# A change to a kernel

A Trainium2 kernel in Tile for eight cores. Each change is traced through the code before it is run; then its result is given, and at the end why.

## The inputs

From the reference program:

~~~python
kernel_name = 'mk_adj_resnorm_d4_adj_r2_ae16e1'
~~~

The reference program's inputs, by name, type and shape, before any split over the cores:

~~~text
x: bfloat16 [16, 512, 128]
adj: bfloat16 [512, 512]
L0_gnn_alpha_train: bfloat16 [512]
L0_gnn_w: bfloat16 [128, 128]
L0_gnn_d: bfloat16 [128]
L0_gnn_fc_in_w: bfloat16 [128, 128]
L0_gnn_fc_in_b: bfloat16 [128]
L1_gnn_W1: bfloat16 [256, 128]
L1_gnn_b1: bfloat16 [256]
L1_gnn_g1: bfloat16 [256]
L1_gnn_be1: bfloat16 [256]
L1_gnn_W2: bfloat16 [128, 256]
L1_gnn_b2: bfloat16 [128]
L1_gnn_g2: bfloat16 [128]
L1_gnn_be2: bfloat16 [128]
L2_gnn_W: bfloat16 [128, 384]
L3_gnn_W: bfloat16 [128, 128]
L3_gnn_a: bfloat16 [256, 1]
~~~

## The kernel

This version passes the check below.

~~~python
from math import comb
import concourse.bass as bass
from concourse import mybir
F32 = mybir.dt.float32
BF = mybir.dt.bfloat16
AF = mybir.ActivationFunctionType
ALU = mybir.AluOpType
AX = mybir.AxisListType
ET = mybir.EngineType
GROUPS = [list(range(8))]
DT = 0.125
EPS = 1e-5
def input_shard_spec():
    return {"x": (("core_a", "core_b", "hbm"), None, None)}
def kernel(tc, ins, outs):
    nc = tc.nc
    out = outs[0]
    x, adj = ins["x"], ins["adj"]
    V, S, P, T, D = nc.vector, nc.scalar, nc.gpsimd, nc.tensor, nc.sync
    with (
        tc.tile_pool(name="sb", bufs=1) as sb,
        tc.tile_pool(name="wk", bufs=2) as wk,
        tc.tile_pool(name="ps", bufs=1, space=bass.MemoryType.PSUM) as ps,
    ):
        ms = tc.manual_schedule(engines={ET.PE, ET.Activation, ET.DVE})
        ms.__enter__()
        def bank(tag, shape, dt=F32):
            return ps.tile(shape, dt, name="p" + tag, tag=tag)
        def blk(tile_, t, u):
            return tile_[:, t].rearrange("p (q u) -> p q u", u=4)[:, :, u]
        idf = sb.tile([128, 128], F32, name="idf")
        P.memset(idf[:], 0.0)
        P.affine_select(out=idf[:], in_=idf[:], compare_op=ALU.not_equal, fill=1.0, base=0,
                        pattern=[[-1, 128]], channel_multiplier=1)
        vv = sb.tile([128, 4, 128], BF, name="vv")
        bpad = sb.tile([128, 3, 128], BF, name="bpad")
        ctab = sb.tile([128, 8, 9], F32, name="ctab")
        va = sb.tile([128, 2, 4, 4, 33], BF, name="va")
        wh = sb.tile([128, 2, 4, 129], BF, name="wh")
        P.memset(ctab[:], 0.0)
        for k in range(8):
            for p in range(8 - k):
                P.memset(ctab[:, k, p:p + 1], DT * comb(k + p, k) + (1.0 if k == 0 and p == 0 else 0.0))
            P.memset(ctab[:, k, 8:9], float(comb(8, k)))
        hm = sb.tile([128, 4], BF, name="hm")
        P.memset(hm[:], 0.0)
        for h in range(4):
            P.memset(hm[32 * h:32 * h + 32, h:h + 1], 1.0)
        P.memset(vv[:], 0.0)
        P.memset(vv[:, :, 0:1], 1.0)
        P.memset(bpad[:], 0.0)
        P.memset(va[:, :, :, :, 32:33], 1.0)
        P.memset(wh[:, :, :, 128:129], 1.0)
        A_sb = sb.tile([128, 4, 512], BF, name="A_sb")
        x_sb = sb.tile([128, 2, 4, 128], BF, name="x_sb")
        w_sb = sb.tile([128, 128], BF, name="w_sb")
        fc_sb = sb.tile([128, 128], BF, name="fc_sb")
        al_sb = sb.tile([128, 4], BF, name="al_sb")
        d_sb = sb.tile([128, 1], F32, name="d_sb")
        d_bf = sb.tile([128, 1], BF, name="d_bf")
        fb_sb = sb.tile([128, 1], BF, name="fb_sb")
        W1_sb = sb.tile([128, 2, 128], BF, name="W1_sb")
        W2_sb = sb.tile([128, 256], BF, name="W2_sb")
        gb_bf = sb.tile([128, 6], BF, name="gb_bf")
        qkv_sb = sb.tile([128, 384], BF, name="qkv_sb")
        W3_sb = sb.tile([128, 128], BF, name="W3_sb")
        a3_sb = sb.tile([128, 2], BF, name="a3_sb")
        adjv = adj.rearrange("(p t) j -> p t j", t=4)
        D.dma_start(out=w_sb[:], in_=ins["L0_gnn_w"][:, :])
        S.dma_start(out=al_sb[:], in_=ins["L0_gnn_alpha_train"].rearrange("(p t) -> p t", t=4))
        S.dma_start(out=d_bf[:], in_=ins["L0_gnn_d"].rearrange("(p o) -> p o", o=1))
        D.dma_start(out=A_sb[:, 0:2], in_=adjv[:, 0:2])
        S.dma_start(out=A_sb[:, 2:4], in_=adjv[:, 2:4])
        D.dma_start(out=fc_sb[:], in_=ins["L0_gnn_fc_in_w"][:, :])
        D.dma_start(out=x_sb[:], in_=x.rearrange("b (p t) d -> p b t d", t=4))
        D.dma_start(out=fb_sb[:], in_=ins["L0_gnn_fc_in_b"].rearrange("(p o) -> p o", o=1))
        D.dma_start(out=W1_sb[:], in_=ins["L1_gnn_W1"].rearrange("(f p) d -> p f d", p=128))
        D.dma_start(out=W2_sb[:], in_=ins["L1_gnn_W2"][:, :])
        D.dma_start(out=W3_sb[:], in_=ins["L3_gnn_W"][:, :])
        D.dma_start(out=qkv_sb[:], in_=ins["L2_gnn_W"][:, :])
        D.dma_start(out=gb_bf[:, 0:2], in_=ins["L1_gnn_g1"].rearrange("(f p) -> p f", p=128))
        D.dma_start(out=gb_bf[:, 2:4], in_=ins["L1_gnn_be1"].rearrange("(f p) -> p f", p=128))
        D.dma_start(out=gb_bf[:, 4:5], in_=ins["L1_gnn_g2"].rearrange("(p o) -> p o", o=1))
        D.dma_start(out=gb_bf[:, 5:6], in_=ins["L1_gnn_be2"].rearrange("(p o) -> p o", o=1))
        D.dma_start(out=a3_sb[:], in_=ins["L3_gnn_a"].rearrange("(c p) o -> p (c o)", p=128))
        S.preload_act_table_set("natural_log_exp_and_others")
        def gather(dst, src, pattern="R p f -> S p R f"):
            with tc.collective(replica_groups=GROUPS, shared_outs=[dst], sems=1) as cc:
                inc = cc.remote_dma_broadcast_einops(dst, src, remote_sem=cc.sems[0], repeat=pattern)
                cc.wait_inc(cc.sems[0], inc, acquire=[dst])
        def mm(o, lhsT, rhs, start, stop):
            T.matmul(o, lhsT=lhsT, rhs=rhs, start=start, stop=stop, skip_group_check=True)
        def warm(dst, n, cols=512):
            for _ in range(n):
                T.matmul(dst[:, 0:cols], lhsT=zw[:, 0:128], rhs=zw[:, 0:cols], start=True, stop=True)
        def gather(dst, src, pattern="R p f -> S p R f"):
            with tc.collective(replica_groups=GROUPS, shared_outs=[dst], sems=1) as cc:
                inc = cc.remote_dma_broadcast_einops(dst, src, remote_sem=cc.sems[0], repeat=pattern)
                cc.wait_inc(cc.sems[0], inc, acquire=[dst])
        def mm(o, lhsT, rhs, start, stop):
            T.matmul(o, lhsT=lhsT, rhs=rhs, start=start, stop=stop, skip_group_check=True)
        def warm(dst, n, cols=512):
            for _ in range(n):
                T.matmul(dst[:, 0:cols], lhsT=zw[:, 0:128], rhs=zw[:, 0:cols], start=True, stop=True)
        pid = nc.vector.partition_id()
        zw = sb.tile([128, 512], BF, name="zw")
        V.memset(zw[:], 0.0)
        pwc = bank("A2", [128, 2, 512])
        warm(pwc[:, 0], 6)
        ones = sb.tile([128, 128], BF, name="ones")
        V.memset(ones[:], 1.0)
        eps = sb.tile([128, 1], F32, name="eps")
        V.memset(eps[:], EPS)
        idb = sb.tile([128, 128], BF, name="idb")
        V.tensor_copy(out=idb[:], in_=idf[:])
        F = sb.tile([128, 7, 128], F32, name="F")
        Rb = sb.tile([128, 9, 128], BF, name="Rb")
        cen = Rb[:, 8]
        V.tensor_scalar(out=F[:, 0], in0=idf[:], scalar1=-1.0 / 128, scalar2=None, op0=ALU.add)
        V.tensor_copy(out=cen, in_=F[:, 0])
        i875 = sb.tile([128, 128], F32, name="i875")
        V.tensor_scalar(out=i875[:], in0=idf[:], scalar1=1.0 - DT, scalar2=None, op0=ALU.mult)
        s_c = sb.tile([128, 4], F32, name="s_c")
        ns_c = sb.tile([128, 4], F32, name="ns_c")
        S.activation(out=s_c[:], in_=al_sb[:], func=AF.Exp, scale=-1.0)
        V.tensor_scalar(out=s_c[:], in0=s_c[:], scalar1=1.0, scalar2=2.0 / DT, op0=ALU.add, op1=ALU.mult)
        V.reciprocal(out=s_c[:], in_=s_c[:])
        V.tensor_scalar(out=ns_c[:], in0=s_c[:], scalar1=-1.0, scalar2=None, op0=ALU.mult)
        V.tensor_scalar(out=d_sb[:], in0=d_bf[:], scalar1=0.0, scalar2=1.0, op0=ALU.max, op1=ALU.min)
        wT = sb.tile([128, 128], F32, name="wT")
        wdT = sb.tile([128, 128], F32, name="wdT")
        pw = bank("s0", [128, 128], BF)
        T.transpose(pw[:], w_sb[:], idb[:])
        warm(pwc[:, 0], 2)
        V.tensor_copy(out=wT[:], in_=pw[:])
        V.tensor_scalar(out=wdT[:], in0=pw[:], scalar1=d_sb[:], scalar2=DT, op0=ALU.mult, op1=ALU.mult)
        W1f = sb.tile([128, 128], F32, name="W1f")
        mm(pwc[:, 1, 0:128], wT[:], wdT[:], True, False)
        mm(pwc[:, 1, 0:128], idf[:], i875[:], False, True)
        M_sb = sb.tile([128, 4, 512], BF, name="M_sb")
        MT = sb.tile([128, 4, 512], BF, name="MT")
        AT = sb.tile([128, 4, 512], BF, name="AT")
        pat = bank("A1", [128, 4, 4, 128], BF)
        pm0 = bank("A0", [128, 2, 4, 256], BF)
        pmt = [bank("s0", [128, 4, 128], BF)[:], bank("s1", [128, 4, 128], BF)[:], pm0[:, 0, :, 0:128], pm0[:, 1, :, 0:128]]
        def mscale(t, eng):
            if eng == "v":
                V.tensor_scalar(out=M_sb[:, t], in0=A_sb[:, t], scalar1=s_c[:, t:t + 1], scalar2=None, op0=ALU.mult)
            else:
                S.activation(out=M_sb[:, t], in_=A_sb[:, t], func=AF.Copy, scale=s_c[:, t:t + 1])
        def mdiag(t):
            dg = blk(M_sb, t, t)
            V.scalar_tensor_tensor(out=dg, in0=idb[:], scalar=ns_c[:, t:t + 1], in1=dg, op0=ALU.mult, op1=ALU.add)
        def atr(t):
            for mt in range(4):
                T.transpose(pat[:, t, mt], blk(A_sb, t, mt), idb[:])
        def mtr(t):
            for mt in range(4):
                T.transpose(pmt[t][:, mt], blk(M_sb, t, mt), idb[:])
        def mtev(t, eng):
            eng(out=MT[:, :, t * 128:(t + 1) * 128], in_=pmt[t])
        mscale(3, "s")
        S.copy(out=W1f[:], in_=pwc[:, 1, 0:128])
        for t in range(3):
            mscale(t, "v")
            mdiag(t)
        mdiag(3)
        atr(0)
        mtr(0)
        atr(1)
        mm(pwc[:, 0, 0:128], W1f[:], F[:, 0], True, False)
        mm(pwc[:, 0, 128:256], W1f[:], W1f[:], False, True)
        mtr(1)
        atr(2)
        mtr(2)
        atr(3)
        mtr(3)
        mtev(0, S.copy)
        mtev(1, S.copy)
        S.copy(out=F[:, 1:3], in_=pwc[:, 0, 0:256].rearrange("p (a b) -> p a b", a=2))
        mtev(2, V.tensor_copy)
        mtev(3, V.tensor_copy)
        mtb = sb.tile([128, 4, 64], BF, name="mtb")
        V.tensor_copy(out=mtb[:], in_=MT[:, :, bass.ds(pid * 64, 64)])
        mm(pwc[:, 1, 0:384], F[:, 2], F[:, 0:3], True, True)
        S.copy(out=F[:, 3:6], in_=pwc[:, 1, 0:384].rearrange("p (a b) -> p a b", a=3))
        ck = sb.tile([128, 9], F32, name="ck")
        V.tensor_copy(out=ck[:], in_=ctab[:, bass.ds(pid, 1), :].rearrange("p a c -> p (a c)"))
        cidk = sb.tile([128, 8, 128], BF, name="cidk")
        for p in range(8):
            V.tensor_scalar(out=cidk[:, p], in0=idb[:], scalar1=ck[:, p:p + 1], scalar2=None, op0=ALU.mult)
        c2 = sb.tile([128, 4, 64], BF, name="c2")
        c3 = sb.tile([128, 4, 64], BF, name="c3")
        c2all = sb.tile([128, 8, 256], BF, name="c2all")
        c3all = sb.tile([128, 4, 8, 64], BF, name="c3all")
        xT = sb.tile([128, 2, 4, 128], BF, name="xT")
        def mpow(src, dst, tag):
            pc = bank(tag, [128, 4, 64])
            for mt in range(4):
                for kt in range(4):
                    mm(pc[:, mt], blk(M_sb, kt, mt), src[:, kt], kt == 0, kt == 3)
            V.tensor_copy(out=dst[:], in_=pc[:])
        mpow(mtb, c2, "s0")
        gather(c2all[:], c2[:].rearrange("p a b -> p (a b)"))
        px = bank("s1", [128, 2, 4, 128], BF)
        for b in range(2):
            for t in range(4):
                T.transpose(px[:, b, t], x_sb[:, b, t], idb[:])
        V.tensor_copy(out=xT[:], in_=px[:])
        mm(pwc[:, 0, 0:256], F[:, 5], F[:, 0:2], True, False)
        mm(pwc[:, 0, 256:512], F[:, 5], F[:, 3:5], False, True)
        S.copy(out=F[:, 6], in_=pwc[:, 0, 0:128])
        for p, sl in ((1, 1), (2, 3), (3, 4)):
            V.tensor_copy(out=Rb[:, 8 - p], in_=F[:, sl])
        mpow(c2, c3, "s1")
        gather(c3all[:], c3[:], "R p m c -> S p m R c")
        M2T = c2all[:].rearrange("p r (m c) -> p r m c", m=4)
        M3T = c3all[:].rearrange("p m r c -> p m (r c)")
        mm(pwc[:, 1, 0:128], F[:, 5], F[:, 6], True, True)
        for q in range(4):
            (S.copy if q % 2 else V.tensor_copy)(out=Rb[:, 4 - q], in_=pwc[:, 0, q * 128:(q + 1) * 128])
        V.tensor_copy(out=Rb[:, 0], in_=pwc[:, 1, 0:128])
        fck = sb.tile([128, 128], BF, name="fck")
        fbk = sb.tile([128, 1], BF, name="fbk")
        rsel = sb.tile([128, 128], BF, name="rsel")
        V.tensor_scalar(out=fck[:], in0=fc_sb[:], scalar1=ck[:, 8:9], scalar2=None, op0=ALU.mult)
        V.tensor_scalar(out=fbk[:], in0=fb_sb[:], scalar1=ck[:, 8:9], scalar2=None, op0=ALU.mult)
        V.tensor_copy(out=rsel[:], in_=Rb[:, bass.ds(pid, 1), :].rearrange("p a c -> p (a c)"))
        MxT = sb.tile([128, 2, 4, 128], BF, name="MxT")
        M2xT = sb.tile([128, 2, 4, 128], BF, name="M2xT")
        def mx(b):
            pm = bank("s%d" % b, [128, 512])
            for mt in range(4):
                mm(pm[:], x_sb[:, b, mt], MT[:, mt], mt == 0, mt == 3)
            S.copy(out=MxT[:, b].rearrange("p a b -> p (a b)"), in_=pm[:])
        mx(0)
        pg = bank("A0", [128, 2, 512])
        for p in range(8):
            mm(pg[:, 0, 0:128], cidk[:, p], Rb[:, 8 - p], p == 0, False)
        mm(pg[:, 0, 0:128], fck[:], rsel[:], False, False)
        mm(pg[:, 0, 128:129], rsel[:], fbk[:], False, True)
        mm(pg[:, 1, 0:128], fc_sb[:], cen, True, False)
        mm(pg[:, 1, 128:129], cen, fb_sb[:], False, True)
        gk = sb.tile([128, 130], BF, name="gk")
        g8 = sb.tile([128, 130], BF, name="g8")
        gall = sb.tile([128, 8, 130], BF, name="gall")
        V.tensor_copy(out=gk[:, 0:129], in_=pg[:, 0, 0:129])
        V.memset(gk[:, 129:130], 0.0)
        gather(gall[:], gk[:])
        V.tensor_copy(out=g8[:, 0:129], in_=pg[:, 1, 0:129])
        mx(1)
        for t in range(4):
            S.copy(out=AT[:, :, t * 128:(t + 1) * 128], in_=pat[:, t])
        rsum = sb.tile([128, 4], F32, name="rsum")
        dgs = sb.tile([128, 4], F32, name="dgs")
        junk = sb.tile([128, 4, 128], F32, name="junk")
        for t in range(4):
            V.tensor_reduce(out=rsum[:, t:t + 1], in_=A_sb[:, t], axis=AX.X, op=ALU.add)
            P.tensor_tensor(out=junk[:, t], in0=blk(A_sb, t, t), in1=idf[:], op=ALU.mult)
        V.scalar_tensor_tensor(out=vv[:, :, 1], in0=rsum[:], scalar=-1.0, in1=s_c[:], op0=ALU.add, op1=ALU.mult)
        for b in range(2):
            pm = bank("s%d" % b, [128, 512])
            for mt in range(4):
                mm(pm[:], x_sb[:, b, mt], M2T[:, :, mt], mt == 0, mt == 3)
            if b:
                V.tensor_copy(out=M2xT[:, b].rearrange("p a b -> p (a b)"), in_=pm[:])
            else:
                S.copy(out=M2xT[:, b].rearrange("p a b -> p (a b)"), in_=pm[:])
        pv_ = bank("A0", [128, 2, 512])
        for t in range(4):
            for mt in range(4):
                mm(pv_[:, 0, t:t + 1], MT[:, mt, t * 128:(t + 1) * 128], vv[:, mt, 1:2], mt == 0, mt == 3)
        for mt in range(4):
            for kt in range(4):
                mm(pv_[:, 1, mt:mt + 1], blk(A_sb, kt, mt), ones[:, 0:1], kt == 0, kt == 3)
        V.tensor_copy(out=vv[:, :, 2], in_=pv_[:, 0, 0:4])
        V.tensor_reduce(out=dgs[:], in_=junk[:], axis=AX.X, op=ALU.add)
        V.tensor_tensor(out=dgs[:], in0=rsum[:], in1=dgs[:], op=ALU.subtract)
        dinv = sb.tile([128, 4], F32, name="dinv")
        V.tensor_tensor(out=dinv[:], in0=pv_[:, 1, 0:4], in1=dgs[:], op=ALU.add)
        S.activation(out=dinv[:], in_=dinv[:], func=AF.Ln, bias=1.0)
        S.activation(out=dinv[:], in_=dinv[:], func=AF.Exp, scale=-0.5)
        vT = sb.tile([128, 4, 128], BF, name="vT")
        beta = sb.tile([128, 3, 128], BF, name="beta")
        for i in range(2):
            V.tensor_copy(out=bpad[:, i, 0:3], in_=gall[:, 3 * i:3 * i + 3, 128])
        V.tensor_copy(out=bpad[:, 2, 0:2], in_=gall[:, 6:8, 128])
        V.tensor_copy(out=bpad[:, 2, 2:3], in_=g8[:, 128:129])
        pvt = bank("s0", [128, 7, 128], BF)
        for t in range(4):
            T.transpose(pvt[:, t], vv[:, t], idb[:])
        pqs = {}
        def qpart(i, r, lt, first=False, last=False):
            k = 3 * i + r
            g = g8[:, 0:128] if k == 8 else gall[:, k, 0:128]
            for t in range(4):
                for b in range(2):
                    mm(pqs[i][:, t, b], lt[:, b, t], g, first and b == 0 and t % 2 == 0,
                       last and b == 1 and t % 2 == 1)
        def qbias(i):
            for t in range(4):
                mm(pqs[i][:, t], vT[:, t], beta[:, i].unsqueeze(1).to_broadcast([128, 2, 128]), False, False)
        def m3y(i, Y):
            for t in range(4):
                for mt in range(4):
                    mm(pqs[i][:, t], M3T[:, mt, t * 128:(t + 1) * 128], Y[:, mt], False, mt == 3 and t % 2 == 1)
        def yev(i):
            Y = wk.tile([128, 4, 2, 128], BF, name="Y", tag="Y")
            V.tensor_copy(out=Y[:, 0:2], in_=pqs[i][:, 0:2])
            S.copy(out=Y[:, 2:4], in_=pqs[i][:, 2:4])
            return Y
        pqs[2] = bank("A2", [128, 4, 2, 128])
        qpart(2, 2, M2xT, first=True)
        for i in range(3):
            T.transpose(pvt[:, 4 + i], bpad[:, i], idb[:])
        V.tensor_copy(out=vT[:], in_=pvt[:, 0:4])
        S.copy(out=beta[:], in_=pvt[:, 4:7])
        qpart(2, 0, xT)
        qpart(2, 1, MxT)
        for t in range(4):
            mm(pqs[2][:, t], vT[:, t], beta[:, 2].unsqueeze(1).to_broadcast([128, 2, 128]), False, t % 2 == 1)
        Y = yev(2)
        pqs[1] = bank("A1", [128, 4, 2, 128])
        qpart(1, 0, xT, first=True)
        qpart(1, 1, MxT)
        qbias(1)
        qpart(1, 2, M2xT)
        mkT = sb.tile([128, 4, 512], BF, name="mkT")
        dgd = sb.tile([128, 4, 128], BF, name="dgd")
        for t in range(4):
            V.tensor_scalar(out=dgd[:, t], in0=idb[:], scalar1=dinv[:, t:t + 1], scalar2=None, op0=ALU.mult)
        pdb = bank("s1", [128, 512])
        mm(pdb[:], ones[:], dgd[:], True, True)
        dbc = sb.tile([128, 512], BF, name="dbc")
        S.copy(out=dbc[:], in_=pdb[:])
        m3y(1, Y)
        AhT = sb.tile([128, 4, 512], BF, name="AhT")
        def ahat(mt):
            V.tensor_scalar(out=mkT[:, mt], in0=AT[:, mt], scalar1=0.0, scalar2=None, op0=ALU.not_equal)
            dg = AT[:, mt, mt * 128:(mt + 1) * 128]
            V.tensor_tensor(out=dg, in0=dg, in1=idb[:], op=ALU.add)
            V.scalar_tensor_tensor(out=AhT[:, mt], in0=AT[:, mt], scalar=dinv[:, mt:mt + 1], in1=dbc[:], op0=ALU.mult, op1=ALU.mult)
        ahat(0)
        Y = yev(1)
        pqs[0] = bank("A0", [128, 4, 2, 128])
        qpart(0, 1, MxT, first=True)
        qpart(0, 2, M2xT)
        qpart(0, 0, xT)
        qbias(0)
        for mt in range(1, 4):
            ahat(mt)
        m3y(0, Y)
        z0 = pqs[0]
        nmk = sb.tile([128, 4, 512], BF, name="nmk")
        for mt in range(4):
            P.tensor_scalar(out=nmk[:, mt], in0=mkT[:, mt], scalar1=-1.0, scalar2=1e30, op0=ALU.add, op1=ALU.mult)
        W1T = sb.tile([128, 2, 128], BF, name="W1T")
        W2T = sb.tile([128, 2, 128], BF, name="W2T")
        W3T = sb.tile([128, 128], BF, name="W3T")
        pt = bank("s0", [128, 7, 128], BF)
        for f in range(2):
            T.transpose(pt[:, f], W1_sb[:, f], idb[:])
            T.transpose(pt[:, 2 + f], W2_sb[:, f * 128:(f + 1) * 128], idb[:])
        T.transpose(pt[:, 4], W3_sb[:], idb[:])
        for i in range(2):
            T.transpose(pt[:, 5 + i], qkv_sb[:, i * 128:(i + 1) * 128], idb[:])
        pdum = bank("A1", [128, 512])
        warm(pdum, 12)
        def stats_v(z, rs):
            n = len(z)
            st = wk.tile([128, n, 6], F32, name="lst", tag="lst%d" % n)
            mv = wk.tile([128, n, 2], F32, name="lmv", tag="lmv%d" % n)
            for t in range(n):
                V.bn_stats(out=st[:, t], in_=z[t])
            for t in range(n):
                V.bn_aggr(out=mv[:, t], in_=st[:, t])
            return mv
        def rstd(rs, var, scale=1.0):
            S.activation(out=rs, in_=var, func=AF.Ln, bias=eps[:], scale=scale)
            S.activation(out=rs, in_=rs, func=AF.Exp, scale=-0.5)
        def stats_s(z):
            n = len(z)
            sq = wk.tile([128, n], F32, name="lsq", tag="lsq%d" % n)
            jk = wk.tile([128, n, 128], BF, name="ljk", tag="ljk%d" % n)
            for t in range(n):
                S.activation(out=jk[:, t], in_=z[t], func=AF.Square, accum_out=sq[:, t:t + 1])
            return sq
        x1 = sb.tile([128, 2, 4, 128], BF, name="x1")
        rsA = wk.tile([128, 4], F32, name="rsA", tag="rsA")
        rsB = wk.tile([128, 4], F32, name="rsB", tag="rsB")
        mvA = stats_v([z0[:, t, b] for t in (0, 1) for b in (0, 1)], rsA)
        sqB = stats_s([z0[:, t, b] for t in (2, 3) for b in (0, 1)])
        rstd(rsA[:], mvA[:, :, 1])
        rstd(rsB[:], sqB[:], 1.0 / 128)
        for rs_, t0 in ((rsA, 0), (rsB, 2)):
            V.tensor_tensor(out=x1[:, :, t0:t0 + 2].rearrange("p b t d -> p t b d"), in0=z0[:, t0:t0 + 2],
                            in1=rs_[:].rearrange("p (t b) -> p t b", b=2).unsqueeze(3).to_broadcast([128, 2, 2, 128]), op=ALU.mult)
        S.copy(out=W1T[:], in_=pt[:, 0:2])
        S.copy(out=W2T[:], in_=pt[:, 2:4])
        S.copy(out=W3T[:], in_=pt[:, 4])
        qkT = sb.tile([128, 2, 128], BF, name="qkT")
        S.copy(out=qkT[:], in_=pt[:, 5:7])
        mh = sb.tile([128, 4, 128], BF, name="mh")
        qz = sb.tile([128, 4, 128], BF, name="qz")
        P.tensor_tensor(out=qz[:], in0=qkT[:, 0].unsqueeze(1).to_broadcast([128, 4, 128]), in1=hm[:].unsqueeze(2).to_broadcast([128, 4, 128]), op=ALU.mult)
        gb = sb.tile([128, 6], F32, name="gb")
        aggT = sb.tile([128, 2, 512], BF, name="aggT")
        hps = [bank("A%d" % (f + 1), [128, 2, 512]) for f in range(2)]
        st1 = sb.tile([128, 2, 2, 6], F32, name="st1")
        def agg(b):
            pm = bank("s%d" % b, [128, 512])
            for mt in range(4):
                mm(pm[:], x1[:, b, mt], AhT[:, mt], mt == 0, mt == 3)
            S.copy(out=aggT[:, b], in_=pm[:])
        def hid(b):
            for f in range(2):
                mm(hps[f][:, b], W1T[:, f], aggT[:, b], True, True)
                V.bn_stats(out=st1[:, f, b], in_=hps[f][:, b])
        agg(0)
        agg(1)
        hid(0)
        hid(1)
        st1a = sb.tile([128, 8, 24], F32, name="st1a")
        gather(st1a[:], st1[:].rearrange("p a b c -> p (a b c)"))
        W3e = sb.tile([128, 129], BF, name="W3e")
        wa1 = sb.tile([128, 128], BF, name="wa1")
        pwa = bank("s1", [128, 132])
        mm(pwa[:, 0:128], W3T[:], cen, True, False)
        mm(pwa[:, 128:130], W3T[:], a3_sb[:], False, True)
        V.tensor_copy(out=W3e[:, 0:128], in_=pwa[:, 0:128])
        V.tensor_copy(out=W3e[:, 128:129], in_=pwa[:, 129:130])
        V.tensor_copy(out=wa1[:], in_=pwa[:, 128:129].to_broadcast([128, 128]))
        V.tensor_copy(out=gb[:], in_=gb_bf[:])
        pmh = bank("s0", [128, 4, 128])
        for h in range(4):
            mm(pmh[:, h], qz[:, h], qkT[:, 1], h == 0, h == 3)
        S.copy(out=mh[:], in_=pmh[:])
        pdum = bank("s1", [128, 512])
        warm(pdum, 10)
        mv1 = sb.tile([128, 2, 2], F32, name="mv1")
        st1c = sb.tile([128, 2, 8, 12], F32, name="st1c")
        V.tensor_copy(out=st1c[:].rearrange("p f r c -> p r f c"), in_=st1a[:].rearrange("p r (f c) -> p r f c", f=2))
        for f in range(2):
            V.bn_aggr(out=mv1[:, f], in_=st1c[:, f].rearrange("p r c -> p (r c)"))
        rs1 = sb.tile([128, 2], F32, name="rs1")
        sc1 = sb.tile([128, 2], F32, name="sc1")
        nsh1 = sb.tile([128, 2], F32, name="nsh1")
        sh1 = sb.tile([128, 1], F32, name="sh1")
        rstd(rs1[:], mv1[:, :, 1])
        V.tensor_tensor(out=sc1[:], in0=rs1[:], in1=gb[:, 0:2], op=ALU.mult)
        V.tensor_tensor(out=nsh1[:], in0=sc1[:], in1=mv1[:, :, 0], op=ALU.mult)
        V.tensor_tensor(out=sh1[:], in0=gb[:, 2:3], in1=nsh1[:, 0:1], op=ALU.subtract)
        V.tensor_tensor(out=nsh1[:, 1:2], in0=nsh1[:, 1:2], in1=gb[:, 3:4], op=ALU.subtract)
        h_sb = sb.tile([128, 2, 2, 512], BF, name="h_sb")
        po = bank("A0", [128, 2, 512])
        st2 = sb.tile([128, 2, 6], F32, name="st2")
        oT = sb.tile([128, 2, 512], BF, name="oT")
        for b in range(2):
            S.activation(out=h_sb[:, 0, b], in_=hps[0][:, b], func=AF.Relu, scale=sc1[:, 0:1], bias=sh1[:])
            V.tensor_scalar(out=h_sb[:, 1, b], in0=hps[1][:, b], scalar1=sc1[:, 1:2], scalar2=nsh1[:, 1:2], op0=ALU.mult, op1=ALU.max)
        warm(pdum, 4)
        for b in range(2):
            for f in range(2):
                mm(po[:, b], W2T[:, f], h_sb[:, f, b], f == 0, f == 1)
        for b in range(2):
            V.bn_stats(out=st2[:, b], in_=po[:, b])
            S.copy(out=oT[:, b], in_=po[:, b])
        st2a = sb.tile([128, 8, 12], F32, name="st2a")
        gather(st2a[:], st2[:].rearrange("p a b -> p (a b)"))
        pz = bank("A2", [128, 2, 2, 2, 128])
        for h in range(2):
            for b in range(2):
                mm(pz[:, h, b], idb[:], x1[:, b, 2 * h:2 * h + 2], b == 0, False)
        warm(pdum, 8)
        mv2 = sb.tile([128, 2], F32, name="mv2")
        V.bn_aggr(out=mv2[:], in_=st2a[:].rearrange("p r c -> p (r c)"))
        rs2 = sb.tile([128, 1], F32, name="rs2")
        sc2 = sb.tile([128, 1], F32, name="sc2")
        sh2 = sb.tile([128, 1], F32, name="sh2")
        rstd(rs2[:], mv2[:, 1:2])
        csc = sb.tile([128, 128], BF, name="csc")
        csh = sb.tile([128, 128], BF, name="csh")
        V.tensor_tensor(out=sc2[:], in0=rs2[:], in1=gb[:, 4:5], op=ALU.mult)
        V.tensor_scalar(out=csc[:], in0=cen, scalar1=sc2[:], scalar2=None, op0=ALU.mult)
        V.tensor_tensor(out=sh2[:], in0=sc2[:], in1=mv2[:, 0:1], op=ALU.mult)
        V.tensor_tensor(out=sh2[:], in0=gb[:, 5:6], in1=sh2[:], op=ALU.subtract)
        V.tensor_scalar(out=csh[:], in0=cen, scalar1=sh2[:], scalar2=None, op0=ALU.mult)
        x2 = sb.tile([128, 2, 4, 128], BF, name="x2")
        for b in range(2):
            for h in range(2):
                for t in range(2):
                    mm(pz[:, h, b, t], oT[:, b, (2 * h + t) * 128:(2 * h + t + 1) * 128], csc[:], False, False)
        for h in range(2):
            mm(pz[:, h], ones[:], csh[:].unsqueeze(1).unsqueeze(1).to_broadcast([128, 2, 2, 128]), False, True)
        x2T = sb.tile([128, 2, 4, 128], BF, name="x2T")
        yT = sb.tile([128, 2, 4, 512], BF, name="yT")
        z2 = sb.tile([128, 2, 4, 128], F32, name="z2")
        x3 = sb.tile([128, 2, 4, 128], BF, name="x3")
        x3T = sb.tile([128, 2, 4, 128], BF, name="x3T")
        z3 = sb.tile([128, 2, 4, 128], F32, name="z3")
        x4 = sb.tile([128, 2, 4, 128], BF, name="x4")
        outv = out.rearrange("(r b) (p t) d -> b p r t d", b=2, t=4)
        rs_l = sb.tile([128, 2, 2, 2], F32, name="rs_l")
        pdum = bank("s1", [128, 512])
        warm(pdum, 12)
        for b in range(2):
            mvA = stats_v([pz[:, 0, b, t] for t in range(2)], None)
            sqB = stats_s([pz[:, 1, b, t] for t in range(2)])
            S.activation(out=rs_l[:, 1, b], in_=sqB[:], func=AF.Ln, bias=eps[:], scale=1.0 / 128)
            S.activation(out=rs_l[:, 0, b], in_=mvA[:, :, 1], func=AF.Ln, bias=eps[:])
            S.activation(out=rs_l[:, :, b], in_=rs_l[:, :, b], func=AF.Exp, scale=-0.5)
        def x2_apply(b):
            V.tensor_tensor(out=x2[:, b].rearrange("p (h t) d -> p h t d", h=2), in0=pz[:, :, b],
                            in1=rs_l[:, :, b].unsqueeze(3).to_broadcast([128, 2, 2, 128]), op=ALU.mult)
        px2, pys, pvv = {}, {}, {}
        def x2_tr(b, tag):
            px2[b] = bank(tag, [128, 4, 128], BF)
            for t in range(4):
                T.transpose(px2[b][:, t], x2[:, b, t], idb[:])
        def x2_ev(b):
            V.tensor_copy(out=x2T[:, b], in_=px2[b][:])
        def y_mm(b, hs, tag):
            pm = bank(tag, [128, len(hs), 512])
            for i, h in enumerate(hs):
                mm(pm[:, i], mh[:, h], x2T[:, b], True, True)
                pys[(b, h)] = pm[:, i]
        def y_ev(b, h, eng):
            (S.copy if eng == "s" else V.tensor_copy)(out=yT[:, b, h], in_=pys[(b, h)])
        def v_mm(b, tag):
            pm = pvv[b] = bank(tag, [128, 4, 128])
            for t in range(4):
                mm(pm[:, t], x2T[:, b, t], qkv_sb[:, 256:384], t == 0, t == 3)
        def v_ev(b):
            V.tensor_copy(out=va[:, b, :, :, 0:32], in_=pvv[b][:].rearrange("p t (h e) -> p t h e", h=4))
        chunks = [(b, ih, hp, jp) for b in range(2) for ih in range(2) for hp in range(2) for jp in range(2)]
        LAST = (14, 15)
        pscs, pvs, pexs, PTs = {}, {}, {}, {}
        def scores(n):
            b, ih, hp, jp = chunks[n]
            psc = pscs[n] = bank("A%d" % (n % 2), [128, 2, 2, 256])
            mm(psc[:, 0], idb[:], nmk[:, 2 * jp:2 * jp + 2, ih * 256:(ih + 1) * 256], True, False)
            for j in range(2):
                for h in range(2):
                    mm(psc[:, h, j], x2T[:, b, 2 * jp + j], yT[:, b, 2 * hp + h, ih * 256:(ih + 1) * 256], h == 1 and j == 0, j == 1)
        def exps(n):
            pexs[n] = wk.tile([128, 2, 2, 256], BF, name="pex", tag="pex", bufs=4)
            S.activation(out=pexs[n][:], in_=pscs[n][:], func=AF.Exp, scale=float(1.0 / 32 ** 0.5))
        def masks(n):
            b, ih, hp, jp = chunks[n]
            PTs[n] = pexs[n]
            for j in range(2):
                (P if j and n not in LAST else V).tensor_tensor(out=pexs[n][:, 1, j], in0=pexs[n][:, 1, j], in1=mkT[:, 2 * jp + j, ih * 256:(ih + 1) * 256], op=ALU.mult)
        def pv_mm(n):
            b, ih, hp, jp = chunks[n]
            if hp == 0 and jp == 0:
                pvs[(b, ih)] = bank("s0", [128, 2, 4, 33])
            pv = pvs[(b, ih)]
            for j in range(2):
                for t in range(2):
                    for h in range(2):
                        mm(pv[:, t, 2 * hp + h], PTs[n][:, h, j, t * 128:(t + 1) * 128], va[:, b, 2 * jp + j, 2 * hp + h],
                           hp == 0 and jp == 0 and j == 0 and t == 0 and h == 0, hp == 1 and jp == 1 and j == 1 and t == 1 and h == 1)
        mv2s = {}
        def z2_fin(b, ih):
            pv = pvs[(b, ih)]
            rec = wk.tile([128, 2, 4, 1], F32, name="rec", tag="rec")
            V.reciprocal(out=rec[:], in_=pv[:, :, :, 32:33])
            zs = z2[:, b, 2 * ih:2 * ih + 2]
            V.tensor_tensor(out=zs.rearrange("p t (h e) -> p t h e", h=4), in0=pv[:, :, :, 0:32], in1=rec[:].to_broadcast([128, 2, 4, 32]), op=ALU.mult)
            V.tensor_tensor(out=zs, in0=zs, in1=x2[:, b, 2 * ih:2 * ih + 2], op=ALU.add)
        def z2_stats(b, ih):
            mv2s[(b, ih)] = stats_v([z2[:, b, 2 * ih + t] for t in range(2)], None)
        rs2s = {}
        def z2_rstd(b, ih):
            rs2s[(b, ih)] = wk.tile([128, 2], F32, name="rs2_", tag="rs2_")
            rstd(rs2s[(b, ih)][:], mv2s[(b, ih)][:, :, 1])
        def x3_apply(b, ih):
            mv, rs_ = mv2s[(b, ih)], rs2s[(b, ih)]
            for t in range(2):
                V.tensor_scalar(out=x3[:, b, 2 * ih + t], in0=z2[:, b, 2 * ih + t], scalar1=mv[:, t, 0:1], scalar2=rs_[:, t:t + 1],
                                op0=ALU.subtract, op1=ALU.mult)
        r1 = [sb.tile([128, 512], BF, name="r1_%d" % b) for b in range(2)]
        e2 = sb.tile([128, 2, 4], F32, name="e2")
        f2 = sb.tile([128, 2, 4], F32, name="f2")
        pus, ps1s, pws = {}, {}, {}
        px3 = {}
        def x3_tr(b, ih, tag):
            px3[(b, ih)] = bank(tag, [128, 2, 128], BF)
            for t in range(2):
                T.transpose(px3[(b, ih)][:, t], x3[:, b, 2 * ih + t], idb[:])
        def x3_ev(b, ih):
            V.tensor_copy(out=x3T[:, b, 2 * ih:2 * ih + 2], in_=px3[(b, ih)][:])
        def l3_s1(b, ih, tag):
            ps1s[(b, ih)] = bank(tag, [128, 256])
            mm(ps1s[(b, ih)][:], wa1[:], x3T[:, b, 2 * ih:2 * ih + 2], True, True)
        def l3_r1(b, ih):
            S.activation(out=r1[b][:, ih * 256:(ih + 1) * 256], in_=ps1s[(b, ih)][:], func=AF.Exp, scale=0.8)
        def l3_wh(b, ih, tag):
            pws[(b, ih)] = bank(tag, [128, 2, 129])
            for t in range(2):
                mm(pws[(b, ih)][:, t], x3T[:, b, 2 * ih + t], W3e[:], t == 0, t == 1)
        def l3_ef(b, ih):
            S.activation(out=e2[:, b, 2 * ih:2 * ih + 2], in_=pws[(b, ih)][:, :, 128], func=AF.Exp)
            S.activation(out=f2[:, b, 2 * ih:2 * ih + 2], in_=pws[(b, ih)][:, :, 128], func=AF.Exp, scale=0.2)
        def l3_whev(b, ih, eng):
            (S.copy if eng == "s" else V.tensor_copy)(out=wh[:, b, 2 * ih:2 * ih + 2, 0:128], in_=pws[(b, ih)][:, :, 0:128])
        started = set()
        gms = {}
        def l3_gmv(b, jt, c0, c1):
            gt = wk.tile([128, 512], BF, name="gt", tag="gt", bufs=4)
            gm = gms[(b, jt, c0)] = sb.tile([128, 512], BF, name="gm%d%d%d" % (b, jt, c0))
            V.tensor_scalar(out=gt[:, c0:c1], in0=r1[b][:, c0:c1], scalar1=e2[:, b, jt:jt + 1], scalar2=f2[:, b, jt:jt + 1], op0=ALU.mult, op1=ALU.max)
            V.tensor_tensor(out=gm[:, c0:c1], in0=gt[:, c0:c1], in1=mkT[:, jt, c0:c1], op=ALU.mult)
        def l3_gmp(b, jt, c0, c1, last=False):
            gm = gms[(b, jt, c0)]
            if b not in pus:
                pus[b] = bank("A2", [128, 4, 256])
            for t in range(c0 // 128, c1 // 128):
                first = (b, t // 2) not in started
                started.add((b, t // 2))
                mm(pus[b][:, t, 0:129], gm[:, t * 128:(t + 1) * 128], wh[:, b, jt], first, (last or (b == 1 and jt == 3 and t < 2)) and t % 2 == 1)
        def l3_gm(b, jt, c0, c1, last=False):
            l3_gmv(b, jt, c0, c1)
            l3_gmp(b, jt, c0, c1, last)
        sq3 = {}
        rs3 = {}
        def l3_z(b, ih):
            pu = pus[b]
            rec = wk.tile([128, 2, 1], F32, name="rec3", tag="rec3")
            V.reciprocal(out=rec[:], in_=pu[:, 2 * ih:2 * ih + 2, 128:129])
            for t in range(2):
                V.scalar_tensor_tensor(out=z3[:, b, 2 * ih + t], in0=pu[:, 2 * ih + t, 0:128], scalar=rec[:, t], in1=x3[:, b, 2 * ih + t], op0=ALU.mult, op1=ALU.add)
        def l3_rstd(b, ih):
            rs3[(b, ih)] = wk.tile([128, 2], F32, name="rs3_", tag="rs3_")
            sq = stats_s([z3[:, b, 2 * ih + t] for t in range(2)])
            rstd(rs3[(b, ih)][:], sq[:], 1.0 / 128)
        def l3_out(b, ih):
            s_ = slice(2 * ih, 2 * ih + 2)
            V.tensor_tensor(out=x4[:, b, s_], in0=z3[:, b, s_], in1=rs3[(b, ih)][:].unsqueeze(2).to_broadcast([128, 2, 128]), op=ALU.mult)
            allx = sb.tile([128, 8, 256], BF, name="allx%d%d" % (b, ih))
            gather(allx[:], x4[:, b, s_].rearrange("p a b -> p (a b)"))
            av = allx[:].rearrange("p r (t d) -> p r t d", t=2)
            D.dma_start(out=outv[b, :, 0:4, s_], in_=av[:, 0:4])
            D.dma_start(out=outv[b, :, 4:8, s_], in_=av[:, 4:8])
        def l3_x4(b, ih):
            s_ = slice(2 * ih, 2 * ih + 2)
            V.tensor_tensor(out=x4[:, b, s_], in0=z3[:, b, s_], in1=rs3[(b, ih)][:].unsqueeze(2).to_broadcast([128, 2, 128]), op=ALU.mult)
        def l3_send(b):
            dst = [sb.tile([128, 8, 256], BF, name="allx%d%d" % (b, ih)) for ih in range(2)]
            with tc.collective(replica_groups=GROUPS, shared_outs=[t[:] for t in dst], sems=2) as cc:
                incs = [cc.remote_dma_broadcast_einops(dst[ih][:], x4[:, b, 2 * ih:2 * ih + 2].rearrange("p a b -> p (a b)"),
                                                       remote_sem=cc.sems[ih], repeat="R p f -> S p R f") for ih in range(2)]
                for ih in range(2):
                    cc.wait_inc(cc.sems[ih], incs[ih], acquire=[dst[ih][:]])
            for ih in range(2):
                av = dst[ih][:].rearrange("p r (t d) -> p r t d", t=2)
                D.dma_start(out=outv[b, :, 0:4, 2 * ih:2 * ih + 2], in_=av[:, 0:4])
                (S if b else D).dma_start(out=outv[b, :, 4:8, 2 * ih:2 * ih + 2], in_=av[:, 4:8])
        x2_apply(0)
        x2_tr(0, "s1")
        x2_ev(0)
        x2_apply(1)
        y_mm(0, [0], "s0")
        y_mm(0, [1], "s1")
        y_ev(0, 0, "s")
        y_ev(0, 1, "v")
        scores(0)
        v_mm(0, "s1")
        y_mm(0, [2, 3], "A2")
        x2_tr(1, "s0")
        fa = {
            0: lambda: y_ev(0, 2, "s"),
            2: lambda: y_ev(1, 0, "s"),
            3: lambda: y_ev(1, 2, "s"),
            6: lambda: z2_rstd(0, 0),
            9: lambda: (l3_r1(0, 0), l3_ef(0, 0)),
            10: lambda: z2_rstd(0, 1),
            13: lambda: (l3_r1(0, 1), l3_ef(0, 1)),
            14: lambda: z2_rstd(1, 0),
        }
        fv = {
            0: lambda: (v_ev(0), y_ev(0, 3, "v")),
            1: lambda: x2_ev(1),
            2: lambda: y_ev(1, 1, "v"),
            3: lambda: y_ev(1, 3, "v"),
            4: lambda: v_ev(1),
            5: lambda: (z2_fin(0, 0), z2_stats(0, 0)),
            7: lambda: x3_apply(0, 0),
            8: lambda: x3_ev(0, 0),
            9: lambda: (l3_whev(0, 0, "v"), z2_fin(0, 1), z2_stats(0, 1)),
            11: lambda: x3_apply(0, 1),
            12: lambda: x3_ev(0, 1),
            13: lambda: (l3_whev(0, 1, "v"), z2_fin(1, 0), z2_stats(1, 0)),
            14: lambda: (l3_gmv(0, 0, 0, 512), l3_gmv(0, 1, 0, 512)),
            15: lambda: (x3_apply(1, 0), l3_gmv(0, 2, 0, 512)),
        }
        fp = {
            1: lambda: y_mm(1, [0, 1], "A2"),
            2: lambda: y_mm(1, [2, 3], "A2"),
            3: lambda: v_mm(1, "s1"),
            7: lambda: x3_tr(0, 0, "s1"),
            8: lambda: (l3_s1(0, 0, "A2"), l3_wh(0, 0, "s1")),
            11: lambda: x3_tr(0, 1, "s1"),
            12: lambda: (l3_s1(0, 1, "A2"), l3_wh(0, 1, "s1")),
            15: lambda: (x3_tr(1, 0, "s1"), l3_gmp(0, 0, 0, 512), l3_gmp(0, 1, 0, 512)),
        }
        for n in range(16):
            exps(n)
            if n in fa:
                fa[n]()
            if n < 15:
                scores(n + 1)
            if n in fv:
                fv[n]()
            masks(n)
            if n >= 1:
                pv_mm(n - 1)
            if n in fp:
                fp[n]()
        x3_ev(1, 0)
        l3_gmv(0, 3, 0, 512)
        pv_mm(15)
        l3_s1(1, 0, "A0")
        l3_wh(1, 0, "s1")
        l3_r1(1, 0)
        l3_ef(1, 0)
        l3_whev(1, 0, "s")
        l3_gmp(0, 2, 0, 512)
        l3_gmp(0, 3, 0, 512, True)
        z2_fin(1, 1)
        z2_stats(1, 1)
        z2_rstd(1, 1)
        l3_z(0, 0)
        x3_apply(1, 1)
        x3_tr(1, 1, "A0")
        l3_rstd(0, 0)
        l3_z(0, 1)
        x3_ev(1, 1)
        l3_s1(1, 1, "A1")
        l3_wh(1, 1, "s1")
        l3_r1(1, 1)
        l3_ef(1, 1)
        l3_whev(1, 1, "s")
        l3_rstd(0, 1)
        l3_gm(1, 0, 0, 256)
        l3_gm(1, 1, 0, 256)
        l3_x4(0, 0)
        l3_gm(1, 0, 256, 512)
        l3_gm(1, 1, 256, 512)
        l3_x4(0, 1)
        l3_send(0)
        l3_gm(1, 2, 0, 512)
        l3_gm(1, 3, 0, 512, True)
        for ih in range(2):
            l3_z(1, ih)
            l3_rstd(1, ih)
        for ih in range(2):
            l3_x4(1, ih)
        l3_send(1)
        ms.__exit__(None, None, None)
~~~

## The check

Each version is built for the chip and then run in the instruction-level simulator with its race detector on. The run must end, and the outputs must be finite and agree with the reference within bounds. A version can fail by a data race, a semaphore race, a deadlock, NaN or inf, wrong values, a read of memory that it has not written, or a refusal by the build. The simulator fills memory that was never written with NaN and refuses most reads of bytes that still belong to an earlier tile. Tile gives a tile its slot at its first write; tiles of one tag take their slots in the order in which the code first writes them, while other ready work may be reordered; a deadlock over slots is found when the kernel is built. The race detector takes semaphore waits and drains, with what follows from them, as order. Queue order serves between TensorE's matmuls and transposes, except in the row-tile case below; on another engine it does not order a compute instruction's write after an earlier compute instruction's read, whatever the distance. It also counts as data races, when nothing orders them, two engines on one PSUM bank and 32-partition quadrant, reads included; two matmuls from different row tiles of one tiling mode into one bank and quadrant; and two Pool instructions in which different Q7 cores both read or both write the same 16 partitions, the cores being counted from each operand's start partition. A wait on an engine's compute instruction covers its earlier compute instructions. Most reads of SBUF or PSUM bytes last written under another tensor's name are refused, padding included.

## Change 1, to the kernel above

~~~diff
--- before.py
+++ after.py
@@ -533,7 +533,7 @@
         def v_ev(b):
             V.tensor_copy(out=va[:, b, :, :, 0:32], in_=pvv[b][:].rearrange("p t (h e) -> p t h e", h=4))
         chunks = [(b, ih, hp, jp) for b in range(2) for ih in range(2) for hp in range(2) for jp in range(2)]
-        LAST = (14, 15)
+        LAST = (15,)
         pscs, pvs, pexs, PTs = {}, {}, {}, {}
         def scores(n):
             b, ih, hp, jp = chunks[n]
@@ -553,7 +553,7 @@
         def pv_mm(n):
             b, ih, hp, jp = chunks[n]
             if hp == 0 and jp == 0:
-                pvs[(b, ih)] = bank("s0", [128, 2, 4, 33])
+                pvs[(b, ih)] = bank("s%d" % ih, [128, 2, 4, 33])
             pv = pvs[(b, ih)]
             for j in range(2):
                 for t in range(2):
@@ -590,15 +590,15 @@
                 T.transpose(px3[(b, ih)][:, t], x3[:, b, 2 * ih + t], idb[:])
         def x3_ev(b, ih):
             V.tensor_copy(out=x3T[:, b, 2 * ih:2 * ih + 2], in_=px3[(b, ih)][:])
-        def l3_s1(b, ih, tag):
-            ps1s[(b, ih)] = bank(tag, [128, 256])
-            mm(ps1s[(b, ih)][:], wa1[:], x3T[:, b, 2 * ih:2 * ih + 2], True, True)
-        def l3_r1(b, ih):
-            S.activation(out=r1[b][:, ih * 256:(ih + 1) * 256], in_=ps1s[(b, ih)][:], func=AF.Exp, scale=0.8)
-        def l3_wh(b, ih, tag):
-            pws[(b, ih)] = bank(tag, [128, 2, 129])
+        def l3_mm(b, ih, tag):
+            pm = bank(tag, [128, 2, 512])
+            ps1s[(b, ih)] = pm[:, 0, 0:256]
+            pws[(b, ih)] = pm[:, 1, 0:258].rearrange("p (t c) -> p t c", t=2)
+            mm(ps1s[(b, ih)], wa1[:], x3T[:, b, 2 * ih:2 * ih + 2], True, True)
             for t in range(2):
                 mm(pws[(b, ih)][:, t], x3T[:, b, 2 * ih + t], W3e[:], t == 0, t == 1)
+        def l3_r1(b, ih):
+            S.activation(out=r1[b][:, ih * 256:(ih + 1) * 256], in_=ps1s[(b, ih)], func=AF.Exp, scale=0.8)
         def l3_ef(b, ih):
             S.activation(out=e2[:, b, 2 * ih:2 * ih + 2], in_=pws[(b, ih)][:, :, 128], func=AF.Exp)
             S.activation(out=f2[:, b, 2 * ih:2 * ih + 2], in_=pws[(b, ih)][:, :, 128], func=AF.Exp, scale=0.2)
@@ -606,22 +606,22 @@
             (S.copy if eng == "s" else V.tensor_copy)(out=wh[:, b, 2 * ih:2 * ih + 2, 0:128], in_=pws[(b, ih)][:, :, 0:128])
         started = set()
         gms = {}
-        def l3_gmv(b, jt, c0, c1):
+        def l3_gmv(b, jt, c0, c1, eng=V):
             gt = wk.tile([128, 512], BF, name="gt", tag="gt", bufs=4)
             gm = gms[(b, jt, c0)] = sb.tile([128, 512], BF, name="gm%d%d%d" % (b, jt, c0))
             V.tensor_scalar(out=gt[:, c0:c1], in0=r1[b][:, c0:c1], scalar1=e2[:, b, jt:jt + 1], scalar2=f2[:, b, jt:jt + 1], op0=ALU.mult, op1=ALU.max)
-            V.tensor_tensor(out=gm[:, c0:c1], in0=gt[:, c0:c1], in1=mkT[:, jt, c0:c1], op=ALU.mult)
-        def l3_gmp(b, jt, c0, c1, last=False):
+            eng.tensor_tensor(out=gm[:, c0:c1], in0=gt[:, c0:c1], in1=mkT[:, jt, c0:c1], op=ALU.mult)
+        def l3_gmp(b, jt, c0, c1):
             gm = gms[(b, jt, c0)]
             if b not in pus:
-                pus[b] = bank("A2", [128, 4, 256])
+                pus[b] = bank("A0" if b else "A2", [128, 4, 256])
             for t in range(c0 // 128, c1 // 128):
                 first = (b, t // 2) not in started
                 started.add((b, t // 2))
-                mm(pus[b][:, t, 0:129], gm[:, t * 128:(t + 1) * 128], wh[:, b, jt], first, (last or (b == 1 and jt == 3 and t < 2)) and t % 2 == 1)
-        def l3_gm(b, jt, c0, c1, last=False):
-            l3_gmv(b, jt, c0, c1)
-            l3_gmp(b, jt, c0, c1, last)
+                mm(pus[b][:, t, 0:129], gm[:, t * 128:(t + 1) * 128], wh[:, b, jt], first, jt == 3 and t % 2 == 1)
+        def l3_gm(b, jt, c0, c1, eng=V):
+            l3_gmv(b, jt, c0, c1, eng)
+            l3_gmp(b, jt, c0, c1)
         sq3 = {}
         rs3 = {}
         def l3_z(b, ih):
@@ -665,96 +665,106 @@
         y_ev(0, 0, "s")
         y_ev(0, 1, "v")
         scores(0)
+        scores(1)
+        y_mm(0, [2, 3], "A2")
         v_mm(0, "s1")
-        y_mm(0, [2, 3], "A2")
         x2_tr(1, "s0")
         fa = {
             0: lambda: y_ev(0, 2, "s"),
-            2: lambda: y_ev(1, 0, "s"),
-            3: lambda: y_ev(1, 2, "s"),
+            3: lambda: y_ev(1, 0, "s"),
+            5: lambda: y_ev(1, 2, "s"),
             6: lambda: z2_rstd(0, 0),
-            9: lambda: (l3_r1(0, 0), l3_ef(0, 0)),
-            10: lambda: z2_rstd(0, 1),
+            10: lambda: (z2_rstd(0, 1), l3_r1(0, 0), l3_ef(0, 0)),
             13: lambda: (l3_r1(0, 1), l3_ef(0, 1)),
             14: lambda: z2_rstd(1, 0),
         }
         fv = {
-            0: lambda: (v_ev(0), y_ev(0, 3, "v")),
+            0: lambda: (y_ev(0, 3, "v"), v_ev(0)),
             1: lambda: x2_ev(1),
-            2: lambda: y_ev(1, 1, "v"),
-            3: lambda: y_ev(1, 3, "v"),
-            4: lambda: v_ev(1),
-            5: lambda: (z2_fin(0, 0), z2_stats(0, 0)),
+            3: lambda: y_ev(1, 1, "v"),
+            5: lambda: z2_fin(0, 0),
+            6: lambda: y_ev(1, 3, "v"),
             7: lambda: x3_apply(0, 0),
-            8: lambda: x3_ev(0, 0),
-            9: lambda: (l3_whev(0, 0, "v"), z2_fin(0, 1), z2_stats(0, 1)),
-            11: lambda: x3_apply(0, 1),
+            8: lambda: v_ev(1),
+            9: lambda: z2_fin(0, 1),
+            11: lambda: (l3_whev(0, 0, "v"), x3_apply(0, 1)),
             12: lambda: x3_ev(0, 1),
-            13: lambda: (l3_whev(0, 1, "v"), z2_fin(1, 0), z2_stats(1, 0)),
-            14: lambda: (l3_gmv(0, 0, 0, 512), l3_gmv(0, 1, 0, 512)),
-            15: lambda: (x3_apply(1, 0), l3_gmv(0, 2, 0, 512)),
+            13: lambda: z2_fin(1, 0),
+            14: lambda: (l3_whev(0, 1, "v"), l3_gmv(0, 0, 0, 512)),
+            15: lambda: (x3_apply(1, 0), l3_gmv(0, 1, 0, 512)),
+        }
+        fv2 = {
+            5: lambda: z2_stats(0, 0),
+            9: lambda: (z2_stats(0, 1), x3_ev(0, 0)),
+            13: lambda: z2_stats(1, 0),
         }
         fp = {
-            1: lambda: y_mm(1, [0, 1], "A2"),
-            2: lambda: y_mm(1, [2, 3], "A2"),
-            3: lambda: v_mm(1, "s1"),
-            7: lambda: x3_tr(0, 0, "s1"),
-            8: lambda: (l3_s1(0, 0, "A2"), l3_wh(0, 0, "s1")),
-            11: lambda: x3_tr(0, 1, "s1"),
-            12: lambda: (l3_s1(0, 1, "A2"), l3_wh(0, 1, "s1")),
-            15: lambda: (x3_tr(1, 0, "s1"), l3_gmp(0, 0, 0, 512), l3_gmp(0, 1, 0, 512)),
+            2: lambda: y_mm(1, [0, 1], "A2"),
+            4: lambda: y_mm(1, [2, 3], "A2"),
+            7: lambda: v_mm(1, "A2"),
+            8: lambda: x3_tr(0, 0, "A2"),
+            9: lambda: l3_mm(0, 0, "A2"),
+            11: lambda: x3_tr(0, 1, "A2"),
+            12: lambda: l3_mm(0, 1, "A2"),
+            15: lambda: (x3_tr(1, 0, "s0"), l3_gmp(0, 0, 0, 512), l3_gmp(0, 1, 0, 512)),
         }
         for n in range(16):
             exps(n)
             if n in fa:
                 fa[n]()
-            if n < 15:
+            if 0 < n < 15:
                 scores(n + 1)
             if n in fv:
                 fv[n]()
             masks(n)
+            if n in fv2:
+                fv2[n]()
             if n >= 1:
                 pv_mm(n - 1)
             if n in fp:
                 fp[n]()
         x3_ev(1, 0)
-        l3_gmv(0, 3, 0, 512)
         pv_mm(15)
-        l3_s1(1, 0, "A0")
-        l3_wh(1, 0, "s1")
+        l3_gmv(0, 2, 0, 512, P)
+        l3_mm(1, 0, "A0")
         l3_r1(1, 0)
         l3_ef(1, 0)
         l3_whev(1, 0, "s")
-        l3_gmp(0, 2, 0, 512)
-        l3_gmp(0, 3, 0, 512, True)
         z2_fin(1, 1)
         z2_stats(1, 1)
         z2_rstd(1, 1)
-        l3_z(0, 0)
+        l3_gmv(0, 3, 0, 512)
+        l3_gmp(0, 2, 0, 512)
+        l3_gmp(0, 3, 0, 512)
         x3_apply(1, 1)
-        x3_tr(1, 1, "A0")
-        l3_rstd(0, 0)
-        l3_z(0, 1)
+        x3_tr(1, 1, "s0")
+        l3_gm(1, 0, 0, 256)
         x3_ev(1, 1)
-        l3_s1(1, 1, "A1")
-        l3_wh(1, 1, "s1")
+        l3_mm(1, 1, "A1")
         l3_r1(1, 1)
         l3_ef(1, 1)
         l3_whev(1, 1, "s")
+        l3_z(0, 0)
+        l3_rstd(0, 0)
+        l3_gm(1, 1, 0, 256)
+        l3_gm(1, 2, 0, 256)
+        l3_gm(1, 3, 0, 256)
+        l3_gmv(1, 0, 256, 512, P)
+        l3_z(0, 1)
+        l3_z(1, 0)
+        l3_rstd(1, 0)
         l3_rstd(0, 1)
-        l3_gm(1, 0, 0, 256)
-        l3_gm(1, 1, 0, 256)
         l3_x4(0, 0)
-        l3_gm(1, 0, 256, 512)
-        l3_gm(1, 1, 256, 512)
+        l3_gmv(1, 1, 256, 512, P)
+        l3_gmv(1, 2, 256, 512)
+        l3_gmv(1, 3, 256, 512)
+        for jt in range(4):
+            l3_gmp(1, jt, 256, 512)
         l3_x4(0, 1)
         l3_send(0)
-        l3_gm(1, 2, 0, 512)
-        l3_gm(1, 3, 0, 512, True)
-        for ih in range(2):
-            l3_z(1, ih)
-            l3_rstd(1, ih)
-        for ih in range(2):
-            l3_x4(1, ih)
+        l3_x4(1, 0)
+        l3_z(1, 1)
+        l3_rstd(1, 1)
+        l3_x4(1, 1)
         l3_send(1)
         ms.__exit__(None, None, None)
~~~

### Trace

1. The diff, hunk by hunk.
   - `LAST = (15,)`: the j=1 mask of chunk 14 moves to Pool.
   - `pv_mm`: tag becomes `"s%d" % ih`, so ih=1 uses s1.
   - `l3_mm` replaces `l3_s1` and `l3_wh`: one `[128, 2, 512]` two-bank tile, scores in bank 0, Wh in bank 1.
   - `l3_gmv`/`l3_gm`: product engine selectable. `l3_gmp`: `pus[1]` moves to A0, stop becomes `jt == 3 and t % 2 == 1`.
   - Prologue: `scores(1)` early, `v_mm(0)` after `y_mm(0, [2, 3])`.
   - `fa`, `fv`, `fp` rearranged, `fv2` added after `masks`. The tail is reordered, with b=1 split into columns 0:256 and 256:512.

2. Chunk 14 mask. Pool writes `pexs[14][:, 1, 1]` in place, all in SBUF, start partition 0. `pv_mm(14)` at n=15 reads it as a tracked tile, so it waits on Pool. Both operands are bf16 in SBUF, legal for Pool.

3. s0 and s1 ordering; each tag has one slot.
   - s0: y head 0 (read by `y_ev(0, 0)`), `x2_tr(1)` (read by `x2_ev(1)` at n=1), pv(0,0) first written by `pv_mm(0)` at n=1 after that read. pv(0,0) ends with `pv_mm(3)` at n=4 and is read at n=5. pv(1,0) opens at n=9, ends at n=12, is read at n=13. `x3_tr(1, 0, "s0")` is at n=15 and read by `x3_ev(1, 0)`; `x3_tr(1, 1, "s0")` comes later.
   - s1: y head 1, `v_mm(0)` (read at n=0 by `v_ev(0)`), pv(0,1) opened by `pv_mm(4)` at n=5, ended at n=8, read at n=9. pv(1,1) opens at n=13, ends with `pv_mm(15)`, read by `z2_fin(1, 1)`.
   Every old reader precedes the next first write in code.

4. A2 ordering. pz is last read by `x2_apply(1)`, before `y_mm(0, [2, 3])`, whose readers are at n=0.
   - `y_mm(1, [0, 1])` at n=2 is read at n=3; `y_mm(1, [2, 3])` at n=4 is read at n=5 and n=6.
   - `v_mm(1)` at n=7 is read by `v_ev(1)` at n=8; `x3_tr(0, 0)` at the end of n=8 is read by `x3_ev(0, 0)` in `fv2[9]`.
   - `l3_mm(0, 0)` at the end of n=9 is read on ACT at n=10 and by `l3_whev` at n=11; `x3_tr(0, 1)` ends n=11 and is read at n=12.
   - `l3_mm(0, 1)` ends n=12, is read at n=13 and n=14; `pus[0]` opens at n=15.
   No new tile waits on a later reader.

5. A0 and A1. `scores(n+1)` at iteration n reuses the tag of chunk n-1, read by `exps(n-1)` earlier. `scores(1)` takes A1 after `hps[0]` has been consumed by the Relu. `0 < n < 15` issues chunks 2 to 15 exactly once. After the loop `l3_mm(1, 0, "A0")` follows `exps(14)`; `pus[1]` opens on A0 at `l3_gm(1, 0, 0, 256)`, after `l3_r1(1, 0)`, `l3_ef(1, 0)` and `l3_whev(1, 0, "s")`. `l3_mm(1, 1, "A1")` follows `exps(15)`.

6. Are data written before use?
   - Chunk 1 uses heads 0 and 1, present before `scores(1)`. Chunk 2 at n=1 uses heads 2 and 3, evacuated at n=0.
   - Chunk 8, issued at n=7, uses `yT[1]` heads 0 and 1 from n=3. Chunk 10, issued at n=9, uses heads 2 and 3 from n=5 and n=6. `va[1]` is written at n=8; `pv_mm(8)` runs at n=9.
   - `l3_gmv(0, 0, 0, 512)` at n=14 needs all of `r1[0]`: halves come at n=10 and n=13.
   - `l3_gm(1, 2, 0, 256)` needs `e2[1, 2]` and `wh[1, 2]`, produced by `l3_ef(1, 1)` and `l3_whev(1, 1, "s")` above it.
   - The upper half writes `gm10256[:, 256:512]` under key (1,0,256), and `l3_gmp(1, jt, 256, 512)` reads t=2,3 of that tile. Two extra 1 KiB tiles are small growth.

7. Accumulation flags. In `l3_mm`, `pm[:, 1, 0:258]` holds t=0 at 0:129 and t=1 at 129:258 in one bank. The t=0 start clears that bank; t=1 finds clear bits and overwrites, as the Trainium skill's PSUM page describes for `first_mm`. Scores sit in another bank. In `pus[1]`, t=0,1 fill bank 0 and t=2,3 bank 1 (256 fp32 each). Bank 1's start happens at `l3_gmp(1, 0, 256, 512)`, after `l3_z(1, 0)` in code, and it clears only bank 1, so finished bank 0 survives. Stops fall at jt=3, t=1 and t=3, the last matmul of each bank.

8. Does any PSUM access overlap between engines? `l3_z(1, 0)` reads bank 0 of A0 while PE may write bank 1: distinct banks. `l3_ef` on ACT and `l3_whev` on DVE share a bank, but Tile serialises same-bank accesses by two engines.

9. Small rotating tags. `lmv2`: mean/variance tiles are made at n=5, 9, 13 and consumed at n=7, 11, 15; two slots suffice. `rs2_` likewise. `gt` has four slots; Pool reads some, and each read depends only on earlier DVE work.

10. `rs3_` has two slots. Order of first writes: (0,0), (1,0), (0,1), (1,1). At `l3_rstd(0, 1)` both slots are held: (0,0) until `l3_x4(0, 0)`, (1,0) until `l3_x4(1, 0)`. The code has `l3_rstd(1, 0)`, `l3_rstd(0, 1)`, `l3_x4(0, 0)`, so the third tile's writer precedes the first tile's reader. Is that a cycle? The writer is the ACT Ln; the reader is DVE. DVE's order there is `l3_z(0, 1)`, `l3_z(1, 0)`, `l3_x4(0, 0)`; the last needs `z3[0, 0:2]` and `rs3(0,0)`, whose Exp is earlier on ACT. `l3_z(1, 0)` needs `l3_gmp(1, 3, 0, 256)`, whose inputs come from earlier ACT and DVE work. DVE therefore reaches `l3_x4(0, 0)` without the blocked ACT write, and the slot frees. `l3_rstd(1, 1)` comes after `l3_x4(0, 1)` and `l3_x4(1, 0)`. It stalls ACT but makes no cycle, provided the scheduler keeps order per engine.

11. Queue cycles in the tail. PE's `l3_gmp(0, 2)` waits for Pool's `gm020`, which needs DVE's earlier `gt` and `mkT`. `x3_tr(1, 1)` waits for `x3_apply(1, 1)`, which waits for ACT's `z2_rstd(1, 1)`, which waits for `z2_fin(1, 1)` after `pv_mm(15)`, earlier on PE. `l3_mm(1, 1)` waits for `x3_ev(1, 1)`, placed before it. All arrows point backward in code.

12. Pool products read `gt` and `mkT` and write `gm`, all bf16 SBUF from partition 0, so each core keeps its own 16 partitions. The collectives keep order: `l3_send(0)`, then `l3_send(1)`, each after its `l3_x4` pair.

13. Weighing: no race, stale read or wrong flag appeared. The riskiest new access is the write of `rs3(0,1)` ahead of the reader of `rs3(0,0)`; `l3_x4(0, 0)` being on DVE, independent of that write, closes it. The residual risk is a slot deadlock at build. The forecast is a pass.

Verdict before the run: it passes the check (chance of passing: 80 in 100).

### Result

The version passed the check.

## Why change 1 passed

A near version deadlocked:

~~~text
concourse.bass_interp.DeadlockException: Deadlock detected!
Tile pA2_1383 (needed by I-1384, InstMatmult from kernel.py::101) is waiting for a slot of tag 'A2' of pool 'ps' (bufs=1); all of that tag's slots are held by pA2_1319.
If the tiles on a line above must be live at the same time, raise bufs= for their tag or give some of them another tag.
Core 0, ins I-1385, InstMatmult from kernel.py::101 deadlocked waiting for instruction I-1384, InstMatmult from kernel.py::101 to start in instruction I-1385
Core 0, ins I-1388, InstMatmult from kernel.py::101 deadlocked waiting for instruction I-1385, InstMatmult from kernel.py::101 to start in instruction I-1388
[cut]
~~~

From that version to this one:

~~~diff
--- before.py
+++ after.py
@@ -615,5 +615,5 @@
             gm = gms[(b, jt, c0)]
             if b not in pus:
-                pus[b] = bank("A2", [128, 4, 256])
+                pus[b] = bank("A0" if b else "A2", [128, 4, 256])
             for t in range(c0 // 128, c1 // 128):
                 first = (b, t // 2) not in started
~~~

The place most likely to break is the first write of `pus[1]`, at `l3_gm(1, 0, 0, 256)`. The change moves it ahead of `l3_z(0, 0)` and `l3_z(0, 1)`, while `pus[0]` holds the single slot of A2 until `l3_z(0, 1)` has read it. The line that keeps this right is `pus[b] = bank("A0" if b else "A2", [128, 4, 256])`. A0's previous tile is that of `l3_mm(1, 0, "A0")`, whose readers `l3_r1(1, 0)`, `l3_ef(1, 0)` and `l3_whev(1, 0, "s")` stand earlier on ACT.

The near version has `bank("A2", [128, 4, 256])` for both batches. Its message has matmul I-1384 waiting for A2, held by pA2_1319: `pus[1]` behind `pus[0]`, since `pus[1]` is the only tile whose tag differs between the two versions and `pus[0]` is the tile before it on A2. In code order the cycle closes. The matmul needs `l3_z(0, 1)` on DVE. That sits behind `l3_gmv` of `l3_gm(1, 2, 0, 256)`, which reads `e2` from `l3_ef(1, 1)`. That waits for `l3_mm(1, 1, "A1")`, queued on PE behind the blocked matmul, as I-1385 and I-1388 are.

That A2 has one slot is in the message (`bufs=1`) and the code; the slot comes free once every access to its tile is done. `rs3_` also waits forward, but makes no cycle, because DVE reaches `l3_x4(0, 0)` without the waiting write.

On a chip. No chip run of this version is shown, and a pass in the simulator leaves that open.

The trace in hindsight. The forecast was right. Step 5 decided it: it places `pus[1]` on A0 after the three ACT readers of `l3_mm(1, 0, "A0")`. It did not ask what A2 would have done there, and step 13 ranked `rs3_` as the riskiest access instead; the near run shows that the bank tag was a real risk.

Step 11 is false in "All arrows point backward in code": the `rs3_` write of `l3_rstd(0, 1)` waits for `l3_x4(0, 0)`, which comes later in code, as step 10 itself says. Step 10's argument still holds, because DVE reaches `l3_x4(0, 0)` without that write. The pass settles step 13's doubt about a slot deadlock at build; it does not by itself show the engine order that step 10 assumes.

To carry over. When a reorder opens a new tile of a one-slot tag before the old tile's last reader, follow that reader's engine queue back and see whether it needs work queued behind the new tile's first write.
